# Two layers of group norm, eight-head attention and projection with residual

A Trainium2 kernel in raw Bass, and a series of changes to it. Each change is traced through the code, then its result is given.

The kernel runs 16 passes, two layers over eight images, and each pass normalises one image by groups, forms Q, K and V, runs eight heads of attention over 1024 positions, projects and adds the residual. The operands of the projections, the scores and the weighting of V are split into a high and a low float32r part; a product in the projections and the scores is three matmuls that accumulate in one PSUM bank. The sync engine issues all DMAs, among them the `stack` copies that move Q and K to the other half of the partitions. The gpsimd engine does splits and scaling, the scalar engine exponentials and copies, the vector engine statistics, low parts and sums, and the tensor engine matmuls and transposes. All ordering between engines comes from counting semaphores that never reset, several of which start with a credit, so each wait names a running total.

## The inputs

The reference program's inputs, by name, type and shape:

~~~text
x: float32 [8, 512, 32, 32]
L0_conv_norm_w: float32 [512]
L0_conv_norm_b: float32 [512]
L0_conv_qkv_w: float32 [1536, 512]
L0_conv_qkv_b: float32 [1536]
L0_conv_proj_w: float32 [512, 512]
L0_conv_proj_b: float32 [512]
L1_conv_norm_w: float32 [512]
L1_conv_norm_b: float32 [512]
L1_conv_proj_w: float32 [1536, 512]
L1_conv_proj_b: float32 [1536]
L1_conv_out_w: float32 [512, 512]
L1_conv_out_b: float32 [512]
~~~

## The kernel

This version passes the check below.

~~~python
from contextlib import ExitStack
import numpy as np
import concourse.bass as bass
from concourse import mybir
F32 = mybir.dt.float32
F32R = mybir.dt.float32r
I32 = mybir.dt.int32
ALU = mybir.AluOpType
ACT = mybir.ActivationFunctionType
AX = mybir.AxisListType
P = 128
B = 8
LAYERS = 2
C = 512
T = 1024
H = 8
D = C // H
KT = C // P
HALF = 512
NT = T // P
TILES = H * NT
PASSES = LAYERS * B
GROUP = 2 * P
GROUPS = TILES // 2
BLK = T // P
PAIRS = H // 2
PT_STEPS = 2 * NT
NORM_GROUPS = 32
EPS = 1e-5
SCALE = 1.0 / np.sqrt(D)
RSQRT_SEED = 0x5F3759DF
LO_CREDIT, SUM_CREDIT, SPLIT_CREDIT, OUT_CREDIT, PV_CREDIT, STORE_CREDIT = 2, 1, 4, 8, 1, 1
CHAIN = 20
LATER_QK_N = [3] * 12 + [2, 2, 2, 6]
LATER_QK = [sum(LATER_QK_N[m // 4 * 4:m]) for m in range(PT_STEPS)]
def build(nc, x, wqk, wv, wp, bqk, bv, bo, nw, nb, consts, out):
    mid = nc.dram_tensor("layer0_out", (B, C, T), F32, kind="Internal").ap()
    with ExitStack() as ctx:
        base = [(nc.sbuf_base + 63) // 64 * 64]
        def sb(name, shape, dt, at=None):
            size = int(np.prod(shape[1:])) * 4
            where = base[0] if at is None else at
            t = nc.alloc_sbuf_tensor_at(name, shape, dt, offset=where)
            if at is None:
                base[0] += (size + 31) // 32 * 32
            return t
        def sem(name):
            return ctx.enter_context(nc.semaphore(name))
        def f32(ap):
            return ap.bitcast(F32)
        wp_hi = sb("wp_hi", [P, KT, C], F32R)
        wp_at = base[0]
        wp_lo = sb("wp_lo", [P, KT, C], F32R)
        wp_raw = sb("wp_raw", [P, KT, C], F32, at=wp_at)
        pt_hi = sb("pt_hi", [P, 2, BLK, GROUP], F32R)
        pt_lo = sb("pt_lo", [P, 2, BLK, GROUP], F32R)
        wv_raw = [sb(f"wv_raw{s}", [P, C], F32) for s in range(2)]
        wqk_hi = [sb(f"wqk_hi{s}", [P, KT, P], F32R) for s in range(2)]
        wqk_at = [base[0] + s * KT * P * 4 for s in range(2)]
        wqk_lo = [sb(f"wqk_lo{s}", [P, KT, P], F32R) for s in range(2)]
        wqk_raw = [sb(f"wqk_raw{s}", [P, KT, P], F32, at=wqk_at[s]) for s in range(2)]
        xn_hi = sb("xn_hi", [P, KT, T], F32R)
        x_at = base[0]
        xn_lo = sb("xn_lo", [P, KT, T], F32R)
        x_raw = sb("x_raw", [P, KT, T], F32, at=x_at)
        qk = sb("qk", [P, T], F32)
        hi_st = [sb(f"hi_st{s}", [P, T], F32R) for s in range(2)]
        lo_st = [sb(f"lo_st{s}", [P, T], F32R) for s in range(2)]
        hi_sw = [sb(f"hi_sw{s}", [P, T], F32R) for s in range(2)]
        lo_sw = [sb(f"lo_sw{s}", [P, T], F32R) for s in range(2)]
        v_raw = sb("v_raw", [P, BLK, C], F32)
        v_st = [sb(f"v_st{s}", [P, BLK, 2 * D], F32R) for s in range(2)]
        attn = sb("attn", [P, T], F32)
        o_part = [sb(f"o_part{s}", [P, GROUP], F32) for s in range(2)]
        a_hi = sb("a_hi", [P, PAIRS, T], F32R)
        a_lo = sb("a_lo", [P, PAIRS, T], F32R)
        probs = [sb(f"probs{s}", [P, T], F32) for s in range(2)]
        stage = probs + [sb(f"stage{s}", [P, T], F32) for s in range(2)]
        const_sb = sb("const_sb", [P, 2 * P], F32)
        ident, group_mean = const_sb[:, 0:P], const_sb[:, P:2 * P]
        bqk_sb = sb("bqk_sb", [P, LAYERS * H], F32)
        bqk_sc = sb("bqk_sc", [P, LAYERS * H], F32)
        bo_sb = sb("bo_sb", [P, LAYERS * KT], F32)
        bv_sb = sb("bv_sb", [P, LAYERS * KT], F32)
        nw_sb = sb("nw_sb", [P, LAYERS * KT], F32)
        nb_sb = sb("nb_sb", [P, LAYERS * KT], F32)
        row_stats = sb("row_stats", [P, 16], F32)
        qk_scale = row_stats[:, 12:13]
        row_min, row_sum, row_rcp = (row_stats[:, 4 * n:4 * n + 4] for n in range(3))
        bn_part = sb("bn_part", [P, KT, 12], F32)
        bn = sb("bn", [P, KT, 2], F32)
        gmean = sb("gmean", [P, KT], F32)
        work = sb("work", [P, KT], F32)
        spread = sb("spread", [P, KT], F32)
        var_eps = sb("var_eps", [P, KT], F32)
        neg_half = sb("neg_half", [P, KT], F32)
        seed = sb("seed", [P, KT], I32)
        rstd_bits = sb("rstd_bits", [P, KT], I32)
        rstd = rstd_bits[:, :].bitcast(F32)
        norm_a = sb("norm_a", [P, KT], F32)
        norm_b = sb("norm_b", [P, KT], F32)
        scratch = sb("scratch", [P, 8], F32)
        assert base[0] <= nc.sbuf_usable_end, (base[0], nc.sbuf_usable_end)
        wv_hi = pt_hi[:, :, :, :].rearrange("p a b c -> p (a b c)")[:, 0:KT * C].rearrange("p (k n) -> p k n", k=KT)
        wv_lo = pt_lo[:, :, :, :].rearrange("p a b c -> p (a b c)")[:, 0:KT * C].rearrange("p (k n) -> p k n", k=KT)
        ps_s = ctx.enter_context(nc.psum_tensor("ps_s", [P, 2, T], F32))
        ps_t = ctx.enter_context(nc.psum_tensor("ps_t", [P, 2, HALF], F32))
        ps_o = ctx.enter_context(nc.psum_tensor("ps_o", [P, HALF], F32))
        ps_g = ctx.enter_context(nc.psum_tensor("ps_g", [P, HALF], F32))
        s_bank = [ps_s[:, n // 2, (n % 2) * HALF:(n % 2 + 1) * HALF] for n in range(4)]
        t_bank = [ps_t[:, n, :] for n in range(2)]
        o_bank, g_bank = ps_o[:, :], ps_g[:, :]
        stat_bank = t_bank[1]
        out_bank = s_bank + t_bank + [g_bank, o_bank]
        qk_bank = {0: s_bank[0:2], 1: s_bank[2:4]}
        v_bank = 2 * (t_bank + [g_bank, o_bank])
        const_loaded = sem("const_loaded")
        x_loaded = [sem(f"x_loaded{c}") for c in range(KT)]
        wqk_loaded = [sem(f"wqk_loaded{s}") for s in range(2)]
        wp_loaded = sem("wp_loaded")
        wv_loaded = [sem(f"wv_loaded{s}") for s in range(2)]
        stacked = [sem(f"stacked{s}") for s in range(2)]
        res_loaded = sem("res_loaded")
        res_loaded_p = sem("res_loaded_p")
        out_stored = sem("out_stored")
        wqk_hi_done = sem("wqk_hi_done")
        wqk_ready = sem("wqk_ready")
        wv_hi_done = sem("wv_hi_done")
        wv_ready = sem("wv_ready")
        wp_hi_done = sem("wp_hi_done")
        wp_ready = sem("wp_ready")
        xn_f32 = sem("xn_f32")
        xn_hi_done = sem("xn_hi_done")
        xn_ready = sem("xn_ready")
        qk_acc = sem("qk_acc")
        qk_evac = sem("qk_evac")
        qk_hi_done = sem("qk_hi_done")
        qk_split = sem("qk_split")
        v_acc = sem("v_acc")
        v_evac = sem("v_evac")
        v_hi_done = sem("v_hi_done")
        v_ready = sem("v_ready")
        scores_ready = sem("scores_ready")
        min_ready = sem("min_ready")
        exp_ready = sem("exp_ready")
        rcp_ready = sem("rcp_ready")
        probs_ready = sem("probs_ready")
        transposed = sem("transposed")
        hi_ready = sem("hi_ready")
        lo_ready = sem("lo_ready")
        pv_done = sem("pv_done")
        part_ready = sem("part_ready")
        attn_ready = sem("attn_ready")
        a_hi_done = sem("a_hi_done")
        a_ready = sem("a_ready")
        proj_acc = sem("proj_acc")
        out_ready = sem("out_ready")
        half_stat_ready = sem("half_stat_ready")
        stat_ready = sem("stat_ready")
        stat_sum = sem("stat_sum")
        chain = sem("chain")
        setup_done = sem("setup_done")
        waits_passed = sem("waits_passed")
        def within(value, low, high):
            return value.with_bounds(min_val=low, max_val=high)
        def next_pass(i):
            return within(i + 1 - (i + 1) // PASSES, 0, PASSES - 1)
        def lo_at(n, half):
            return 2 * n + half + 1 + LO_CREDIT
        def sum_at(g):
            return g + 1 + SUM_CREDIT
        def a_at(pair, k):
            return 4 * pair + k + 1 + SPLIT_CREDIT
        def pv_at(g):
            return g + 1 + PV_CREDIT
        def stored_before(i):
            return 64 * i + STORE_CREDIT
        def out_at(i, q):
            return 8 * i + q + 1 + OUT_CREDIT
        def wait_alone(eng, semaphore, value):
            eng.wait_ge(semaphore, value)
            eng.sem_inc(waits_passed, 1)
        block = ctx.enter_context(nc.Block())
        @block.sync
        def _(sp):
            def load_x(source, image):
                for c in range(KT):
                    sp.dma_start(x_raw[:, c, :], source[image, c * P:(c + 1) * P, :]).then_inc(x_loaded[c], 16)
            def load_wqk(row, s):
                sp.dma_start(wqk_raw[s][:, :, :], wqk[row, :, :, :]).then_inc(wqk_loaded[s], 16)
            def load_wv(layer, k):
                sp.dma_start(wv_raw[k % 2][:, :], wv[layer, k, :, :]).then_inc(wv_loaded[k % 2], 16)
            def load_wp(layer):
                sp.dma_start(wp_raw[:, :, :], wp[layer, :, :, :].rearrange("k p n -> p k n")).then_inc(wp_loaded, 16)
            def stack(hd, s):
                sp.wait_ge(qk_split, 2 * hd + 2)
                for swapped, straight in ((hi_sw, hi_st), (lo_sw, lo_st)):
                    sp.dma_start(f32(swapped[s][D:P, :]), f32(straight[s][0:D, :])).then_inc(stacked[s], 16)
                    sp.dma_start(f32(swapped[s][0:D, 0:HALF]), f32(straight[s][D:P, 0:HALF])).then_inc(stacked[s], 16)
            def load_res(i, o, done):
                with sp.If(i < B):
                    sp.dma_start(stage[o][:, :], x[within(i, 0, B - 1), o * P:(o + 1) * P, :]).then_inc(done, 16)
                with sp.Else():
                    sp.dma_start(stage[o][:, :], mid[within(i - B, 0, B - 1), o * P:(o + 1) * P, :]).then_inc(done, 16)
            load_x(x, 0)
            sp.dma_start(const_sb[:, :], consts).then_inc(const_loaded, 16)
            sp.dma_start(bqk_sb[:, :], bqk).then_inc(const_loaded, 16)
            sp.dma_start(bo_sb[:, :], bo).then_inc(const_loaded, 16)
            sp.dma_start(nw_sb[:, :], nw).then_inc(const_loaded, 16)
            sp.dma_start(nb_sb[:, :], nb).then_inc(const_loaded, 16)
            sp.dma_start(bv_sb[:, :], bv).then_inc(const_loaded, 16)
            load_wqk(0, 0)
            load_wqk(1, 1)
            for k in range(KT):
                if k >= 2:
                    sp.wait_ge(wv_ready, k - 1)
                load_wv(0, k)
            load_wp(0)
            with sp.Fori(0, PASSES) as i:
                layer = i // B
                nxt = within(i + 1 - (i + 1) // PASSES, 0, PASSES - 1)
                next_layer = within(nxt // B, 0, LAYERS - 1)
                hd0 = H * i
                sp.wait_ge(qk_acc, 2 * hd0 + 2)
                load_wqk(layer * H + 2, 0)
                stack(hd0, 0)
                with sp.Fori(0, PAIRS - 1) as p:
                    for e in range(2):
                        hh = 2 * p + e
                        wait_alone(sp, qk_acc, 2 * (hd0 + hh + 2))
                        if e == 0:
                            load_wqk(within(layer * H + hh + 3, 0, LAYERS * H - 1), 1)
                        else:
                            with sp.If(p < PAIRS - 2):
                                load_wqk(within(layer * H + hh + 3, 0, LAYERS * H - 1), 0)
                            with sp.Else():
                                load_wqk(next_layer * H, 0)
                        stack(hd0 + hh + 1, 1 - e)
                wait_alone(sp, qk_acc, 2 * (hd0 + H))
                with sp.If(nxt < B):
                    load_x(x, within(nxt, 0, B - 1))
                with sp.Else():
                    load_x(mid, within(nxt - B, 0, B - 1))
                load_wqk(next_layer * H + 1, 1)
                stack(hd0 + H - 1, 1)
                wait_alone(sp, out_stored, stored_before(i))
                load_res(i, 2, res_loaded)
                load_res(i, 3, res_loaded)
                for k in range(2):
                    sp.wait_ge(wv_ready, KT * i + k + 3)
                    load_wv(next_layer, k)
                wait_alone(sp, transposed, 2 * TILES * (i + 1))
                load_res(i, 0, res_loaded_p)
                load_res(i, 1, res_loaded_p)
                for k in range(2, KT):
                    sp.wait_ge(wv_ready, KT * (i + 1) + k - 1)
                    load_wv(next_layer, k)
                for o in range(KT):
                    wait_alone(sp, out_ready, out_at(i, 2 * o + 1))
                    with sp.If(i < B):
                        sp.dma_start(mid[within(i, 0, B - 1), o * P:(o + 1) * P, :], stage[o][:, :]).then_inc(out_stored, 16)
                    with sp.Else():
                        sp.dma_start(out[within(i - B, 0, B - 1), o * P:(o + 1) * P, :], stage[o][:, :]).then_inc(out_stored, 16)
                with sp.If(i < B):
                    with sp.If(i > B - 2):
                        load_wp(1)
            sp.wait_ge(out_stored, stored_before(PASSES))
        @block.gpsimd
        def _(pool):
            def split_wqk(hd, s, pair):
                wait_alone(pool, wqk_loaded[s], 16 * (pair + 1))
                nc.gpsimd.tensor_scalar(wqk_hi[s][:, :, :], wqk_raw[s][:, :, :], 1.0, 1.0, ALU.mult, ALU.mult).then_inc(wqk_hi_done, 1)
                pool.wait_ge(wqk_hi_done, hd + 1)
                nc.gpsimd.tensor_tensor(wqk_lo[s][:, :, :], wqk_raw[s][:, :, :], f32(wqk_hi[s][:, :, :]),
                                        ALU.subtract).then_inc(wqk_ready, 1)
            def split_wv(seq, k):
                wait_alone(pool, wv_loaded[k % 2], 16 * (2 * seq + k // 2 + 1))
                nc.gpsimd.tensor_scalar(wv_hi[:, k, :], wv_raw[k % 2][:, :], 1.0, 1.0, ALU.mult, ALU.mult).then_inc(wv_hi_done, 1)
                pool.wait_ge(wv_hi_done, KT * seq + k + 1)
                nc.gpsimd.tensor_tensor(wv_lo[:, k, :], wv_raw[k % 2][:, :], f32(wv_hi[:, k, :]),
                                        ALU.subtract).then_inc(wv_ready, 1)
            def split_wp(layer, k):
                wait_alone(pool, wp_loaded, 16 * (layer + 1))
                nc.gpsimd.tensor_scalar(wp_hi[:, k, :], wp_raw[:, k, :], 1.0, 1.0, ALU.mult, ALU.mult).then_inc(wp_hi_done, 1)
                pool.wait_ge(wp_hi_done, KT * layer + k + 1)
                nc.gpsimd.tensor_tensor(wp_lo[:, k, :], wp_raw[:, k, :], f32(wp_hi[:, k, :]),
                                        ALU.subtract).then_inc(wp_ready, 1)
            def split_qk(hd, s, half):
                cols = slice(half * HALF, (half + 1) * HALF)
                wait_alone(pool, qk_evac, 2 * hd + half + 1)
                nc.gpsimd.tensor_scalar(hi_st[s][:, cols], qk[:, cols], 1.0, 1.0, ALU.mult, ALU.mult).then_inc(qk_hi_done, 1)
                pool.wait_ge(qk_hi_done, 2 * hd + half + 1)
                nc.gpsimd.tensor_tensor(lo_st[s][:, cols], qk[:, cols], f32(hi_st[s][:, cols]),
                                        ALU.subtract).then_inc(qk_split, 1)
            def v_low(hd, hh, s):
                pool.wait_ge(v_hi_done, hd + 1)
                nc.gpsimd.tensor_tensor(v_st[s][:, :, D:2 * D], v_raw[:, :, bass.ds(hh * D, D)],
                                        f32(v_st[s][:, :, 0:D]), ALU.subtract).then_inc(v_ready, 1)
            def normalise(n, m):
                wait_alone(pool, rcp_ready, n + 1)
                nc.gpsimd.tensor_scalar(probs[m % 2][:, :], probs[m % 2][:, :], row_rcp[:, m % 4:m % 4 + 1], 1.0,
                                        ALU.mult, ALU.mult).then_inc(probs_ready, 1)
            def x_normalise(seq, c):
                if c == 0:
                    wait_alone(pool, chain, CHAIN * (seq + 1))
                nc.gpsimd.tensor_scalar(x_raw[:, c, :], x_raw[:, c, :], norm_a[:, c:c + 1], norm_b[:, c:c + 1],
                                        ALU.mult, ALU.add).then_inc(xn_f32, 1)
            nc.gpsimd.memset(scratch[:, 4:6], 0.0).then_inc(a_ready, SPLIT_CREDIT)
            nc.gpsimd.memset(scratch[:, 6:8], 0.0).then_inc(out_stored, STORE_CREDIT)
            split_wqk(0, 0, 0)
            for c in range(KT):
                x_normalise(0, c)
            for k in range(KT):
                split_wv(0, k)
            split_wqk(1, 1, 0)
            def attn_split(pair, p, k):
                cols = slice(k * GROUP, (k + 1) * GROUP)
                src = attn[:, cols].rearrange("p (o t) -> p o t", o=1)
                hi, lo = a_hi[:, bass.ds(p, 1), cols], a_lo[:, bass.ds(p, 1), cols]
                pool.wait_ge(attn_ready, sum_at(8 * pair + 4 + k))
                pool.wait_ge(a_hi_done, 4 * pair + k + 1)
                nc.gpsimd.tensor_tensor(lo, src, f32(hi), ALU.subtract).then_inc(a_ready, 1)
            def pair_steps(i, p, last):
                pair = PAIRS * i + p
                tile = TILES * i + PT_STEPS * p
                for e in range(2):
                    hh = 2 * p + e
                    hd = H * i + hh
                    for j in range(NT):
                        m = NT * e + j
                        if j == 1 and not (last and e == 1):
                            split_qk(hd + 1, 1 - e, 1)
                        if j == 3 and not (last and e == 1):
                            v_low(hd + 1, hh + 1, 1 - e)
                        if e == 1 and j in (5, 7):
                            attn_split(pair, p, (j - 5) // 2)
                        if j == 4 + e and not (last and e == 1):
                            split_wqk(hd + 3, 1 - e, pair + 1 + e)
                        if j == 6 and not last:
                            pool.wait_ge(scores_ready, tile + NT * (e + 1))
                            split_qk(hd + 2, e, 0)
                        if not (last and m + 2 >= PT_STEPS):
                            normalise(tile + m + 2, m + 2)
                attn_split(pair, p, 2)
                if last:
                    pool.wait_ge(pv_done, pv_at(8 * pair + 7))
                    split_wv(i + 1, 0)
                attn_split(pair, p, 3)
                if last:
                    split_wv(i + 1, 1)
                    for c in range(KT):
                        x_normalise(i + 1, c)
                    for k in range(2, KT):
                        split_wv(i + 1, k)
            with pool.Fori(0, PASSES) as i:
                hd0 = H * i
                split_qk(hd0, 0, 0)
                split_qk(hd0, 0, 1)
                split_wqk(hd0 + 2, 0, PAIRS * i + 1)
                with pool.If(i - B * (i // B) < 1):
                    for k in range(KT):
                        split_wp(i // B, k)
                split_qk(hd0 + 1, 1, 0)
                normalise(TILES * i, 0)
                normalise(TILES * i + 1, 1)
                v_low(hd0, 0, 0)
                with pool.Fori(0, PAIRS - 1) as p:
                    pair_steps(i, p, False)
                pair_steps(i, PAIRS - 1, True)
        @block.scalar
        def _(act):
            def evac_qk(hd, col, half, bank, before):
                if before:
                    act.wait_ge(qk_split, 2 * hd + half - 1)
                wait_alone(act, qk_acc, 2 * hd + half + 1)
                nc.scalar.activation(qk[:, half * HALF:(half + 1) * HALF], bank, ACT.Identity,
                                     bias=bqk_sc[:, bass.ds(col, 1)], scale=qk_scale[:, :]).then_inc(qk_evac, 1)
            def v_high(hd, hh, s, groups):
                if groups is not None:
                    act.wait_ge(pv_done, pv_at(groups - 1))
                nc.scalar.copy(v_st[s][:, :, 0:D], v_raw[:, :, bass.ds(hh * D, D)]).then_inc(v_hi_done, 1)
            def exponential(n, m, old):
                act.wait_ge(min_ready, n + 1)
                if old is not None:
                    act.wait_ge(transposed, old)
                nc.scalar.activation(probs[m % 2][:, :], ps_s[:, m % 2, :], ACT.Exp, bias=row_min[:, m % 4:m % 4 + 1],
                                     scale=-1.0, accum_out=row_sum[:, m % 4:m % 4 + 1]).then_inc(exp_ready, 1)
            def high_part(n, m, half):
                act.wait_ge(transposed, 2 * n + half + 1)
                nc.scalar.copy(pt_hi[:, m // 2 % 2, 4 * half:4 * half + 4, (m % 2) * P:(m % 2 + 1) * P],
                               ps_t[:, half, :].rearrange("p (b t) -> p b t", b=4)).then_inc(hi_ready, 1)
            def other_half(g, k):
                src, dst = (slice(D, P), slice(0, D)) if k < 4 else (slice(0, D), slice(D, P))
                act.wait_ge(pv_done, pv_at(g))
                nc.scalar.copy(o_part[k % 2][dst, :], ps_o[src, 0:GROUP]).then_inc(part_ready, 1)
            def x_high(seq, c):
                act.wait_ge(xn_f32, KT * seq + c + 1)
                nc.scalar.copy(xn_hi[:, c, :], x_raw[:, c, :]).then_inc(xn_hi_done, 1)
            def attn_high(pair, p, k):
                cols = slice(k * GROUP, (k + 1) * GROUP)
                act.wait_ge(attn_ready, sum_at(8 * pair + 4 + k))
                nc.scalar.copy(a_hi[:, bass.ds(p, 1), cols],
                               attn[:, cols].rearrange("p (o t) -> p o t", o=1)).then_inc(a_hi_done, 1)
            for c in range(KT):
                x_high(0, c)
            act.wait_ge(setup_done, 2)
            def pair_steps(i, p, last):
                pair = PAIRS * i + p
                tile = TILES * i + PT_STEPS * p
                col = (i // B) * H
                for e in range(2):
                    hh = 2 * p + e
                    hd = H * i + hh
                    for j in range(NT):
                        m = NT * e + j
                        if not last and m >= 4 and m % 2 == 0:
                            other_half(8 * pair + m // 2 - 2, m // 2 - 2)
                        high_part(tile + m, m, 0)
                        high_part(tile + m, m, 1)
                        if m == PT_STEPS - 1 or last and m >= 3 and m % 2 == 1:
                            other_half(8 * pair + (m - 3) // 2, (m - 3) // 2)
                        if not (last and m + 2 >= PT_STEPS):
                            exponential(tile + m + 2, m + 2, 2 * (tile + m) + 2)
                        if j in (3, 7) and not last:
                            evac_qk(hd + 2, col + hh + 2, j // 4, g_bank, True)
                        if j == 2 and not (last and e == 1):
                            v_high(hd + 1, hh + 1, 1 - e, 4 * hd)
                        if e == 1 and j in (4, 6):
                            attn_high(pair, p, (j - 4) // 2)
                attn_high(pair, p, 2)
                other_half(8 * pair + 7, 7)
                attn_high(pair, p, 3)
                if last:
                    for c in range(KT):
                        x_high(i + 1, c)
            with act.Fori(0, PASSES) as i:
                hd0 = H * i
                col = (i // B) * H
                evac_qk(hd0, col, 0, qk_bank[0][0], False)
                evac_qk(hd0, col, 1, qk_bank[0][1], False)
                evac_qk(hd0 + 1, col + 1, 0, qk_bank[1][0], True)
                evac_qk(hd0 + 1, col + 1, 1, qk_bank[1][1], True)
                act.wait_ge(out_stored, stored_before(i))
                exponential(TILES * i, 0, None)
                exponential(TILES * i + 1, 1, None)
                act.wait_ge(v_evac, 8 * i + 8)
                v_high(hd0, 0, 0, None)
                with act.Fori(0, PAIRS - 1) as p:
                    pair_steps(i, p, False)
                pair_steps(i, PAIRS - 1, True)
        @block.vector
        def _(dve):
            def smallest(n, m):
                dve.wait_ge(scores_ready, n + 1)
                nc.vector.tensor_reduce(row_min[:, m % 4:m % 4 + 1], ps_s[:, m % 2, :], AX.X, ALU.min).then_inc(min_ready, 1)
            def reciprocal(n, m):
                dve.wait_ge(exp_ready, n + 1)
                nc.vector.reciprocal(row_rcp[:, m % 4:m % 4 + 1], row_sum[:, m % 4:m % 4 + 1]).then_inc(rcp_ready, 1)
            def low_part(n, m, half):
                dve.wait_ge(hi_ready, 2 * n + half + 1)
                place = (slice(None), m // 2 % 2, slice(4 * half, 4 * half + 4), slice((m % 2) * P, (m % 2 + 1) * P))
                nc.vector.tensor_tensor(pt_lo[place], ps_t[:, half, :].rearrange("p (b t) -> p b t", b=4),
                                        f32(pt_hi[place]), ALU.subtract).then_inc(lo_ready, 1)
            def add_halves(pair, lay, p, k):
                rows = slice(0, D) if k < 4 else slice(D, P)
                cols = slice((k % 4) * GROUP, (k % 4 + 1) * GROUP)
                dve.wait_ge(part_ready, 8 * pair + k + 1)
                if k < 4:
                    dve.wait_ge(a_ready, a_at(pair - 1, k))
                nc.vector.scalar_tensor_tensor(out=attn[rows, cols], in0=ps_o[rows, 0:GROUP],
                                               scalar=bv_sb[rows, bass.ds(lay * KT + p, 1)], in1=o_part[k % 2][rows, :],
                                               op0=ALU.add, op1=ALU.add).then_inc(attn_ready, 1)
            def half_stats(seq, c):
                dve.wait_ge(x_loaded[c], 16 * (seq + 1))
                nc.vector.bn_stats(bn_part[:, c, 0:6], x_raw[:, c, 0:HALF])
                nc.vector.bn_stats(bn_part[:, c, 6:12], x_raw[:, c, HALF:T]).then_inc(half_stat_ready, 1)
            def channel_stats(seq, c):
                wait_alone(dve, half_stat_ready, KT * seq + c + 1)
                nc.vector.bn_aggr(bn[:, c, :], bn_part[:, c, :]).then_inc(stat_ready, 1)
            def link(ins, seq, k):
                ins.then_inc(chain, 1)
                dve.wait_ge(chain, CHAIN * seq + k)
            def group_spread(seq):
                dve.wait_ge(stat_sum, 2 * seq + 1)
                link(nc.vector.tensor_copy(gmean[:, :], stat_bank[:, 0:KT]), seq, 1)
                link(nc.vector.tensor_tensor(work[:, :], bn[:, :, 0], gmean[:, :], ALU.subtract), seq, 2)
                link(nc.vector.tensor_tensor(work[:, :], work[:, :], work[:, :], ALU.mult), seq, 3)
                link(nc.vector.tensor_tensor(spread[:, :], work[:, :], bn[:, :, 1], ALU.add), seq, 4)
            def norm_coefs(seq, lay):
                dve.wait_ge(stat_sum, 2 * seq + 2)
                link(nc.vector.tensor_scalar(var_eps[:, :], stat_bank[:, KT:2 * KT], EPS, None, ALU.add), seq, 5)
                link(nc.vector.tensor_scalar(neg_half[:, :], var_eps[:, :], -0.5, None, ALU.mult), seq, 6)
                link(nc.vector.tensor_scalar(seed[:, :], var_eps[:, :].bitcast(I32), 1, None,
                                             ALU.logical_shift_right), seq, 7)
                link(nc.vector.tensor_scalar(rstd_bits[:, :], seed[:, :], -1.0, float(RSQRT_SEED),
                                             ALU.mult, ALU.add), seq, 8)
                for it in range(3):
                    link(nc.vector.tensor_tensor(work[:, :], rstd, rstd, ALU.mult), seq, 9 + 3 * it)
                    link(nc.vector.tensor_tensor(work[:, :], work[:, :], neg_half[:, :], ALU.mult), seq, 10 + 3 * it)
                    link(nc.vector.scalar_tensor_tensor(out=rstd, in0=work[:, :], scalar=1.5, in1=rstd,
                                                        op0=ALU.add, op1=ALU.mult), seq, 11 + 3 * it)
                link(nc.vector.tensor_tensor(norm_a[:, :], rstd, nw_sb[:, bass.ds(lay * KT, KT)], ALU.mult), seq, 18)
                link(nc.vector.tensor_tensor(work[:, :], gmean[:, :], norm_a[:, :], ALU.mult), seq, 19)
                nc.vector.tensor_tensor(norm_b[:, :], nb_sb[:, bass.ds(lay * KT, KT)], work[:, :],
                                        ALU.subtract).then_inc(chain, 1)
            def x_low(seq, c):
                dve.wait_ge(xn_hi_done, KT * seq + c + 1)
                nc.vector.tensor_tensor(xn_lo[:, c, :], x_raw[:, c, :], f32(xn_hi[:, c, :]),
                                        ALU.subtract).then_inc(xn_ready, 1)
            def evac_v(i, b):
                dve.wait_ge(v_acc, 8 * i + b + 1)
                nc.vector.tensor_copy(v_raw[:, b, :], v_bank[b]).then_inc(v_evac, 1)
            def output(i, lay, q):
                o, cols = q // 2, slice((q % 2) * HALF, (q % 2 + 1) * HALF)
                dve.wait_ge(proj_acc, 8 * i + q + 1)
                dve.wait_ge(res_loaded_p if o < 2 else res_loaded, 32 * (i + 1))
                nc.vector.scalar_tensor_tensor(out=stage[o][:, cols], in0=out_bank[q],
                                               scalar=bo_sb[:, bass.ds(lay * KT + o, 1)], in1=stage[o][:, cols],
                                               op0=ALU.add, op1=ALU.add).then_inc(out_ready, 1)
            nc.vector.memset(scratch[:, 0:1], 0.0).then_inc(lo_ready, LO_CREDIT)
            nc.vector.memset(scratch[:, 1:2], 0.0).then_inc(attn_ready, SUM_CREDIT)
            nc.vector.memset(scratch[:, 2:3], 0.0).then_inc(out_ready, OUT_CREDIT)
            nc.vector.memset(scratch[:, 3:4], 0.0).then_inc(pv_done, PV_CREDIT)
            nc.vector.memset(qk_scale[0:D, :], -SCALE)
            nc.vector.memset(qk_scale[D:P, :], 1.0).then_inc(setup_done, 1)
            for c in range(KT):
                half_stats(0, c)
                if c > 0:
                    channel_stats(0, c - 1)
            channel_stats(0, KT - 1)
            group_spread(0)
            dve.wait_ge(const_loaded, 16 * 6)
            norm_coefs(0, 0)
            dve.wait_ge(setup_done, 1)
            nc.vector.tensor_scalar(bqk_sc[:, :], bqk_sb[:, :], qk_scale[:, :], None, ALU.mult).then_inc(setup_done, 1)
            for c in range(KT):
                x_low(0, c)
            def pair_steps(i, lay, p, last):
                pair = PAIRS * i + p
                tile = TILES * i + PT_STEPS * p
                for m in range(PT_STEPS):
                    if not last and m >= 4 and m % 2 == 0:
                        add_halves(pair, lay, p, m // 2 - 2)
                    if not (last and m + 2 >= PT_STEPS):
                        smallest(tile + m + 2, m + 2)
                    low_part(tile + m, m, 0)
                    low_part(tile + m, m, 1)
                    if m == PT_STEPS - 1 or last and m >= 3 and m % 2 == 1:
                        add_halves(pair, lay, p, (m - 3) // 2)
                    if not (last and m + 2 >= PT_STEPS):
                        reciprocal(tile + m + 2, m + 2)
                    if last and m == PT_STEPS - 2:
                        half_stats(i + 1, 0)
                if last:
                    for c in range(1, KT):
                        half_stats(i + 1, c)
                        channel_stats(i + 1, c - 1)
                    channel_stats(i + 1, KT - 1)
                    group_spread(i + 1)
                add_halves(pair, lay, p, 7)
            with dve.Fori(0, PASSES) as i:
                lay = i // B
                for b in range(4):
                    evac_v(i, b)
                for m in range(2):
                    smallest(TILES * i + m, m)
                    evac_v(i, 4 + 2 * m)
                    reciprocal(TILES * i + m, m)
                    evac_v(i, 5 + 2 * m)
                with dve.Fori(0, PAIRS - 1) as p:
                    pair_steps(i, lay, p, False)
                pair_steps(i, lay, PAIRS - 1, True)
                norm_coefs(i + 1, within(next_pass(i) // B, 0, LAYERS - 1))
                for q in range(3):
                    output(i, lay, q)
                for c in range(KT):
                    x_low(i + 1, c)
                for q in range(3, 8):
                    output(i, lay, q)
        @block.tensor
        def _(pe):
            def mac(bank, stat, mov, n, first, last):
                hi_lo = ((0, 0), (0, 1), (1, 0))[n % 3]
                return nc.tensor.matmul(bank, stat[hi_lo[0]](n // 3), mov[hi_lo[1]](n // 3), start=first, stop=last)
            def qk_part(half, bank, s, lo, hi):
                stat = (lambda k: wqk_hi[s][:, k, :], lambda k: wqk_lo[s][:, k, :])
                mov = tuple((lambda k, xn=xn: xn[:, k, half * HALF:(half + 1) * HALF]) for xn in (xn_hi, xn_lo))
                for n in range(lo, hi):
                    mm = mac(bank, stat, mov, n, n == 0, n == 3 * KT - 1)
                if hi == 3 * KT:
                    mm.then_inc(qk_acc, 1)
            def values(b, lo=0, hi=3 * KT):
                stat = tuple((lambda k, xn=xn: xn[:, k, b * P:(b + 1) * P]) for xn in (xn_hi, xn_lo))
                mov = (lambda k: wv_hi[:, k, :], lambda k: wv_lo[:, k, :])
                for n in range(lo, hi):
                    mm = mac(v_bank[b], stat, mov, n, n == 0, n == 3 * KT - 1)
                if hi == 3 * KT:
                    mm.then_inc(v_acc, 1)
            def project(q, lo, hi):
                o, half = q // 2, q % 2
                stat = tuple((lambda k, w=w: w[:, k, o * P:(o + 1) * P]) for w in (wp_hi, wp_lo))
                mov = tuple((lambda k, a=a: a[:, k, half * HALF:(half + 1) * HALF]) for a in (a_hi, a_lo))
                for n in range(lo, hi):
                    mm = mac(out_bank[q], stat, mov, n, n == 0, n == 3 * KT - 1)
                if hi == 3 * KT:
                    mm.then_inc(proj_acc, 1)
            def scores(m, s):
                tile = slice((m % NT) * P, (m % NT + 1) * P)
                top, low = slice(0, D), slice(D, P)
                first, second = slice(0, HALF), slice(HALF, T)
                for n, (q, k) in enumerate(((0, 0), (1, 0), (0, 1))):
                    nc.tensor.matmul(ps_s[:, m % 2, first], (hi_st, lo_st)[q][s][top, tile],
                                     (hi_sw, lo_sw)[k][s][top, first], start=n == 0, stop=n == 2)
                    mm = nc.tensor.matmul(ps_s[:, m % 2, second], (hi_sw, lo_sw)[q][s][low, tile],
                                          (hi_st, lo_st)[k][s][low, second], start=n == 0, stop=n == 2)
                mm.then_inc(scores_ready, 1)
            def transpose(n, m):
                pe.wait_ge(probs_ready, n + 1)
                for half in range(2):
                    pe.wait_ge(lo_ready, lo_at(n - 1, half))
                    for b in range(4):
                        mm = nc.tensor.transpose(ps_t[:, half, b * P:(b + 1) * P],
                                                 probs[m % 2][:, (4 * half + b) * P:(4 * half + b + 1) * P], ident)
                    mm.then_inc(transposed, 1)
            def weigh(tile, g, hd, k, lo, hi):
                if lo == 0:
                    pe.wait_ge(attn_ready, sum_at(g - 1))
                    pe.wait_ge(v_ready, hd + 1)
                    pe.wait_ge(lo_ready, lo_at(tile + 2 * k + 1, 1))
                for b in range(lo, hi):
                    v = v_st[k // 4][:, b, :]
                    nc.tensor.matmul(ps_o[:, 0:GROUP], v, pt_hi[:, k % 2, b, :], start=(b == 0), stop=False)
                    mm = nc.tensor.matmul(ps_o[:, 0:GROUP], v, pt_lo[:, k % 2, b, :], start=False, stop=(b == BLK - 1))
                if hi == BLK:
                    mm.then_inc(pv_done, 1)
            def group_average(seq, what, cols):
                nc.tensor.matmul(stat_bank[:, cols], group_mean, what, start=True, stop=True).then_inc(stat_sum, 1)
            def average_means(seq):
                pe.wait_ge(stat_ready, KT * (seq + 1))
                group_average(seq, bn[:, :, 0], slice(0, KT))
            def average_spreads(seq):
                pe.wait_ge(chain, CHAIN * seq + 4)
                group_average(seq, spread[:, :], slice(KT, 2 * KT))
            pe.wait_ge(const_loaded, 16 * 6)
            average_means(0)
            average_spreads(0)
            def later_qk(i, m, hd, e, j):
                if m == 0:
                    pe.wait_ge(v_evac, 8 * i + 8)
                if j == 0:
                    pe.wait_ge(wqk_ready, hd + 3)
                if j % 4 == 0:
                    pe.wait_ge(qk_evac, 2 * (hd + 2) + j // 4)
                qk_part(j // 4, g_bank, e, LATER_QK[m], LATER_QK[m] + LATER_QK_N[m])
            def pair_steps(i, p, last):
                pair = PAIRS * i + p
                tile = TILES * i + PT_STEPS * p
                for e in range(2):
                    hh = 2 * p + e
                    hd = H * i + hh
                    for j in range(NT):
                        m = NT * e + j
                        if not (last and m + 2 >= PT_STEPS):
                            pe.wait_ge(exp_ready, tile + m + 1)
                            s = (m + 2) // NT % 2
                            if j == NT - 2:
                                pe.wait_ge(stacked[s], 64 * (4 * i + p + 1 + e))
                            scores(m + 2, s)
                        elif m == PT_STEPS - 2:
                            pe.wait_ge(exp_ready, tile + m + 1)
                            project(0, 0, 3)
                        else:
                            project(0, 3, 6)
                        transpose(tile + m, m)
                        if not last and m < PT_STEPS - 1:
                            later_qk(i, m, hd, e, j)
                        if last and m == 0:
                            pe.wait_ge(wp_ready, KT * (i // B + 1))
                            pe.wait_ge(qk_evac, 2 * H * (i + 1))
                            pe.wait_ge(a_ready, a_at(PAIRS * i + 1, 3))
                            project(6, 0, 6)
                        if last and m == 1:
                            pe.wait_ge(a_ready, a_at(PAIRS * i + 2, 3))
                            project(6, 6, 9)
                        if m >= 2:
                            k = (m - 2) // 2
                            weigh(tile, 8 * pair + k, H * i + 2 * p + k // 4, k, 4 * (m % 2), 4 * (m % 2) + 4)
                        if not last and m == PT_STEPS - 1:
                            later_qk(i, m, hd, e, j)
            with pe.Fori(0, PASSES) as i:
                hd0 = H * i
                pe.wait_ge(wqk_ready, hd0 + 1)
                for half in range(2):
                    pe.wait_ge(out_ready, out_at(i - 1, half))
                    for k in range(KT):
                        if half == 0:
                            pe.wait_ge(xn_ready, KT * i + k + 1)
                        qk_part(half, qk_bank[0][half], 0, 3 * k, 3 * k + 3)
                for b in range(4):
                    pe.wait_ge(out_ready, out_at(i - 1, 4 + b))
                    for k in range(KT):
                        if b == 0:
                            pe.wait_ge(wv_ready, KT * i + k + 1)
                        values(b, 3 * k, 3 * k + 3)
                pe.wait_ge(wqk_ready, hd0 + 2)
                for half in range(2):
                    qk_part(half, qk_bank[1][half], 1, 0, 3 * KT)
                pe.wait_ge(stacked[0], 64 * (4 * i + 1))
                scores(0, 0)
                for b in (4, 5):
                    pe.wait_ge(v_evac, 8 * i + b - 3)
                    values(b)
                pe.wait_ge(qk_evac, 2 * hd0 + 4)
                scores(1, 0)
                for b in (6, 7):
                    pe.wait_ge(v_evac, 8 * i + b - 3)
                    values(b)
                wait_alone(pe, v_evac, 8 * i + 6)
                with pe.Fori(0, PAIRS - 1) as p:
                    pair_steps(i, p, False)
                    pair = PAIRS * i + p
                    weigh(TILES * i + PT_STEPS * p, 8 * pair + 7, H * i + 2 * p + 1, 7, 0, BLK)
                pair_steps(i, PAIRS - 1, True)
                pe.wait_ge(exp_ready, TILES * (i + 1))
                project(0, 6, 9)
                for q in (1, 2):
                    project(q, 0, 9)
                weigh(TILES * i + PT_STEPS * (PAIRS - 1), GROUPS * (i + 1) - 1, H * i + H - 1, 7, 0, BLK)
                wait_alone(pe, lo_ready, lo_at(TILES * (i + 1) - 1, 1))
                average_means(i + 1)
                project(3, 0, 9)
                average_spreads(i + 1)
                project(4, 0, 9)
                pe.wait_ge(a_ready, a_at(PAIRS * i + 3, 3))
                for q in range(5):
                    project(q, 9, 12)
                pe.wait_ge(chain, CHAIN * (i + 2))
                project(5, 0, 12)
                project(6, 9, 12)
                project(7, 0, 12)
def kernel(**inputs):
    import concourse.bacc as bacc
    from concourse.bass_utils import run_bass_kernel_spmd
    def both(name0, name1):
        return np.stack([np.asarray(inputs["L0_conv_" + name0]), np.asarray(inputs["L1_conv_" + name1])])
    def columns(a):
        return np.ascontiguousarray(a.reshape(-1, P).T)
    qkv = both("qkv_w", "proj_w").reshape(LAYERS, H, 3, D, C)
    qkv_b = both("qkv_b", "proj_b").reshape(LAYERS, H, 3, D)
    proj = both("proj_w", "out_w")
    group = np.zeros((P, P), np.float32)
    per = C // NORM_GROUPS
    for g in range(P // per):
        group[g * per:(g + 1) * per, g * per:(g + 1) * per] = 1.0 / per
    wqk = qkv[:, :, 0:2].reshape(LAYERS * H, P, KT, P).transpose(0, 3, 2, 1)
    arrays = {
        "x": np.asarray(inputs["x"]).reshape(B, C, T),
        "wqk": wqk,
        "wv": qkv[:, :, 2].reshape(LAYERS, C, KT, P).transpose(0, 2, 3, 1),
        "wp": proj.reshape(LAYERS, C, KT, P).transpose(0, 2, 3, 1),
        "bqk": columns(qkv_b[:, :, 0:2].reshape(LAYERS, H * P)),
        "bv": columns(qkv_b[:, :, 2].reshape(LAYERS, C)),
        "bo": columns(both("proj_b", "out_b")),
        "nw": columns(both("norm_w", "norm_w")),
        "nb": columns(both("norm_b", "norm_b")),
        "consts": np.concatenate([np.eye(P, dtype=np.float32), group], axis=1),
    }
    arrays = {n: np.ascontiguousarray(a) for n, a in arrays.items()}
    nc = bacc.Bacc("TRN2", target_bir_lowering=False, num_devices=1)
    args = [nc.dram_tensor("in_" + n, a.shape, mybir.dt.from_np(a.dtype), kind="ExternalInput").ap()
            for n, a in arrays.items()]
    out = nc.dram_tensor("out", (B, C, T), F32, kind="ExternalOutput").ap()
    build(nc, *args, out)
    r = run_bass_kernel_spmd(nc, [{"in_" + n: a for n, a in arrays.items()}], core_ids=[0])
    return r.results[0]["out"].reshape(B, C, 32, 32)
~~~

## The check

Each version is built for the chip and then run in the instruction-level simulator with its race detector on. The run must end, and the outputs must be finite and agree with the reference within bounds. A version can fail by a data race (a PSUM bank conflict among them), a semaphore race, a deadlock, NaN or inf, wrong values, a read of memory that it has not written, or a refusal by the build. The simulator fills memory that was never written with NaN and refuses most reads of bytes that still belong to an earlier tile.

## Change 1, to the kernel above

~~~diff
--- before.py
+++ after.py
@@ -573,8 +573,9 @@
                 norm_coefs(i + 1, within(next_pass(i) // B, 0, LAYERS - 1))
                 for q in range(3):
                     output(i, lay, q)
-                for c in range(KT):
-                    x_low(i + 1, c)
+                with dve.If(i < PASSES - 1):
+                    for c in range(KT):
+                        x_low(i + 1, c)
                 for q in range(3, 8):
                     output(i, lay, q)
         @block.tensor
@@ -641,7 +642,7 @@
             def average_spreads(seq):
                 pe.wait_ge(chain, CHAIN * seq + 4)
                 group_average(seq, spread[:, :], slice(KT, 2 * KT))
-            pe.wait_ge(const_loaded, 16 * 6)
+            pe.wait_ge(const_loaded, 16 * 3)
             average_means(0)
             average_spreads(0)
             def later_qk(i, m, hd, e, j):
~~~

The change puts the vector engine's in-loop `x_low` calls under `dve.If(i < PASSES - 1)` and lowers the tensor engine's opening wait on `const_loaded` from 96 to 48. Two things are to be checked: whether every wait on `xn_ready` is still met without the last pass's `x_low` calls, and whether `const_loaded` at 48 means that `const_sb` has fully landed before `average_means(0)` reads `group_mean`.

`x_low` adds one to `xn_ready` per chunk: four before the loop and four from each pass with `i < PASSES - 1`, passes 0 to 14, so 4 + 60 = 64. The tensor engine's `pe.wait_ge(xn_ready, KT * i + k + 1)` reaches 4 * 15 + 4 = 64 in pass 15. The skipped calls served a seventeenth pass, so this place holds.

The sync engine issues six DMAs on `const_loaded` with no wait between them, the one into `const_sb` first, and each adds 16. The Trainium skill, on the page "DMA: Bandwidth & Descriptors", states that the 16 arrives as single steps from engines that finish independently, and that DMAs in flight on one semaphore fill each other's count.

The five later loads can bring up to 80, so 48 can be reached while part of `const_sb` is still on its way. `average_means(0)` then waits only on `stat_ready`, which follows from `x_loaded`. Its matmul can read `group_mean` before it lands: the wait on `const_loaded` is a race.

Verdict: it fails with a semaphore race.

Result: the version failed with a semaphore race.

~~~text
SemaphoreRace: PE (I-2929) waits for semaphore $100 const_loaded >= 48, which can be met by SP (I-113) (incremented it to 16), SP (I-114) (incremented it to 32), SP (I-115) (incremented it to 48) and also by SP (I-116) (incremented it to 64), SP (I-117) (incremented it to 80), SP (I-118) (incremented it to 96): on hardware the wait may pass after either.
~~~

## Change 2, to the kernel above

~~~diff
--- before.py
+++ after.py
@@ -64,10 +64,10 @@
         xn_lo = sb("xn_lo", [P, KT, T], F32R)
         x_raw = sb("x_raw", [P, KT, T], F32, at=x_at)
         qk = sb("qk", [P, T], F32)
-        hi_st = [sb(f"hi_st{s}", [P, T], F32R) for s in range(2)]
-        lo_st = [sb(f"lo_st{s}", [P, T], F32R) for s in range(2)]
-        hi_sw = [sb(f"hi_sw{s}", [P, T], F32R) for s in range(2)]
-        lo_sw = [sb(f"lo_sw{s}", [P, T], F32R) for s in range(2)]
+        q_st = [sb(f"q_st{s}", [P, T], F32R) for s in range(2)]
+        kh_st = [sb(f"kh_st{s}", [P, T], F32R) for s in range(2)]
+        kl_st = [sb(f"kl_st{s}", [P, T], F32R) for s in range(2)]
+        q2_st = [sb(f"q2_st{s}", [P, T], F32R) for s in range(2)]
         v_raw = sb("v_raw", [P, BLK, C], F32)
         v_st = [sb(f"v_st{s}", [P, BLK, 2 * D], F32R) for s in range(2)]
         attn = sb("attn", [P, T], F32)
@@ -119,6 +119,7 @@
         wqk_loaded = [sem(f"wqk_loaded{s}") for s in range(2)]
         wp_loaded = sem("wp_loaded")
         wv_loaded = [sem(f"wv_loaded{s}") for s in range(2)]
+        q_moved = sem("q_moved")
         stacked = [sem(f"stacked{s}") for s in range(2)]
         res_loaded = sem("res_loaded")
         res_loaded_p = sem("res_loaded_p")
@@ -194,9 +195,12 @@
                 sp.dma_start(wp_raw[:, :, :], wp[layer, :, :, :].rearrange("k p n -> p k n")).then_inc(wp_loaded, 16)
             def stack(hd, s):
                 sp.wait_ge(qk_split, 2 * hd + 2)
-                for swapped, straight in ((hi_sw, hi_st), (lo_sw, lo_st)):
-                    sp.dma_start(f32(swapped[s][D:P, :]), f32(straight[s][0:D, :])).then_inc(stacked[s], 16)
-                    sp.dma_start(f32(swapped[s][0:D, 0:HALF]), f32(straight[s][D:P, 0:HALF])).then_inc(stacked[s], 16)
+                sp.dma_start(f32(q_st[s][0:D, :]), f32(kh_st[s][0:D, :])).then_inc(q_moved, 16)
+                sp.dma_start(f32(q_st[s][D:P, :]), f32(kl_st[s][0:D, :])).then_inc(q_moved, 16)
+                sp.dma_start(f32(q2_st[s][D:P, :]), f32(kh_st[s][0:D, :])).then_inc(q_moved, 16)
+                sp.wait_ge(q_moved, 48 * (hd + 1))
+                sp.dma_start(f32(kh_st[s][0:D, :]), f32(kh_st[s][D:P, :])).then_inc(stacked[s], 16)
+                sp.dma_start(f32(kl_st[s][0:D, 0:HALF]), f32(kl_st[s][D:P, 0:HALF])).then_inc(stacked[s], 16)
             def load_res(i, o, done):
                 with sp.If(i < B):
                     sp.dma_start(stage[o][:, :], x[within(i, 0, B - 1), o * P:(o + 1) * P, :]).then_inc(done, 16)
@@ -288,9 +292,9 @@
             def split_qk(hd, s, half):
                 cols = slice(half * HALF, (half + 1) * HALF)
                 wait_alone(pool, qk_evac, 2 * hd + half + 1)
-                nc.gpsimd.tensor_scalar(hi_st[s][:, cols], qk[:, cols], 1.0, 1.0, ALU.mult, ALU.mult).then_inc(qk_hi_done, 1)
+                nc.gpsimd.tensor_scalar(kh_st[s][:, cols], qk[:, cols], 1.0, 1.0, ALU.mult, ALU.mult).then_inc(qk_hi_done, 1)
                 pool.wait_ge(qk_hi_done, 2 * hd + half + 1)
-                nc.gpsimd.tensor_tensor(lo_st[s][:, cols], qk[:, cols], f32(hi_st[s][:, cols]),
+                nc.gpsimd.tensor_tensor(kl_st[s][:, cols], qk[:, cols], f32(kh_st[s][:, cols]),
                                         ALU.subtract).then_inc(qk_split, 1)
             def v_low(hd, hh, s):
                 pool.wait_ge(v_hi_done, hd + 1)
@@ -608,11 +612,11 @@
                 tile = slice((m % NT) * P, (m % NT + 1) * P)
                 top, low = slice(0, D), slice(D, P)
                 first, second = slice(0, HALF), slice(HALF, T)
-                for n, (q, k) in enumerate(((0, 0), (1, 0), (0, 1))):
-                    nc.tensor.matmul(ps_s[:, m % 2, first], (hi_st, lo_st)[q][s][top, tile],
-                                     (hi_sw, lo_sw)[k][s][top, first], start=n == 0, stop=n == 2)
-                    mm = nc.tensor.matmul(ps_s[:, m % 2, second], (hi_sw, lo_sw)[q][s][low, tile],
-                                          (hi_st, lo_st)[k][s][low, second], start=n == 0, stop=n == 2)
+                for cols in (first, second):
+                    nc.tensor.matmul(ps_s[:, m % 2, cols], q_st[s][:, tile], kh_st[s][:, cols], start=True, stop=False)
+                nc.tensor.matmul(ps_s[:, m % 2, first], q_st[s][top, tile], kl_st[s][top, first], start=False, stop=True)
+                mm = nc.tensor.matmul(ps_s[:, m % 2, second], q2_st[s][low, tile], kl_st[s][low, second],
+                                      start=False, stop=True)
                 mm.then_inc(scores_ready, 1)
             def transpose(n, m):
                 pe.wait_ge(probs_ready, n + 1)
@@ -664,7 +668,7 @@
                             pe.wait_ge(exp_ready, tile + m + 1)
                             s = (m + 2) // NT % 2
                             if j == NT - 2:
-                                pe.wait_ge(stacked[s], 64 * (4 * i + p + 1 + e))
+                                pe.wait_ge(stacked[s], 32 * (4 * i + p + 1 + e))
                             scores(m + 2, s)
                         elif m == PT_STEPS - 2:
                             pe.wait_ge(exp_ready, tile + m + 1)
@@ -705,7 +709,7 @@
                 pe.wait_ge(wqk_ready, hd0 + 2)
                 for half in range(2):
                     qk_part(half, qk_bank[1][half], 1, 0, 3 * KT)
-                pe.wait_ge(stacked[0], 64 * (4 * i + 1))
+                pe.wait_ge(stacked[0], 32 * (4 * i + 1))
                 scores(0, 0)
                 for b in (4, 5):
                     pe.wait_ge(v_evac, 8 * i + b - 3)
~~~

The change re-lays the score operands as `q_st`, `kh_st`, `kl_st` and `q2_st`, so that `scores` issues four matmuls, and moves K over Q in place after a `q_moved` wait. Two things are to be checked: whether `q_moved` covers every read of rows `0:D` before `stack` overwrites them, and whether `stacked` at 32 per head covers everything `scores` reads.

`stack` puts three DMAs on `q_moved`, two reading `kh_st[s][0:D, :]` and one `kl_st[s][0:D, :]`: 48 per head. `sp.wait_ge(q_moved, 48 * (hd + 1))` stands in the same call and heads are stacked in order, so the value is everything issued so far and only three full landings meet it. The `kl_st` subtraction also reads those rows, and `qk_split` at `2 * hd + 2` covers it. Both overwriting DMAs come after both waits.

Those two add 32. A slot takes four heads a pass, so `32 * (4 * i + 1)` and `32 * (4 * i + p + 1 + e)` are the full totals through the head about to be scored. Reaching them implies `q_moved`, hence `q_st` and `q2_st`, and `qk_split`, hence rows `D:P`. `scores` leaves `kl_st[0:D, HALF:T]` unread.

The slot's next split follows `pool.wait_ge(scores_ready, tile + NT * (e + 1))`, or at a pass's start `qk_evac`, whose matmuls follow the old scores on the tensor engine. No later head's increments or writes come early.

Verdict: it passes the check.

Result: the version passed the check.

## Change 3, to the kernel above

~~~diff
--- before.py
+++ after.py
@@ -705,7 +705,7 @@
                 pe.wait_ge(wqk_ready, hd0 + 2)
                 for half in range(2):
                     qk_part(half, qk_bank[1][half], 1, 0, 3 * KT)
-                pe.wait_ge(stacked[0], 64 * (4 * i + 1))
+                pe.wait_ge(stacked[0], 32 * (4 * i + 1))
                 scores(0, 0)
                 for b in (4, 5):
                     pe.wait_ge(v_evac, 8 * i + b - 3)
~~~

The change lowers the tensor engine's wait before `scores(0, 0)` at the head of each pass from `64 * (4 * i + 1)` to `32 * (4 * i + 1)` on `stacked[0]`. Two things are to be checked: whether that count in the first pass means all four `stack` DMAs have landed in `hi_sw[0]` and `lo_sw[0]`, and whether in later passes it exceeds what earlier heads left.

`stack(hd0, 0)` issues four DMAs, two into `hi_sw[0]` and two into `lo_sw[0]`, each with `.then_inc(stacked[s], 16)` and no wait between them, so a head brings 64. In the first pass the wait asks for 32 * 1 = 32. The Trainium skill, on the page "DMA: Bandwidth & Descriptors", states that each 16 is posted in single steps by separate engines and that DMAs in flight on one semaphore fill each other's count. Any two of the four, or parts of all four, make 32. `scores(0, 0)` follows directly and reads both `hi_sw[0]` and `lo_sw[0]`, so it can read rows that no DMA has yet filled. The wait is a race over which DMAs met it.

Slot 0 takes heads 0, 2, 4 and 6 of a pass, 4 * 64 = 256. Before pass `i` it holds 256 * i, against a wait for 128 * i + 32. In pass 1 that is 256 against 160, already met before the new head is stacked. This second fault comes a whole pass after the first.

Verdict: it fails with a semaphore race.

Result: the version failed with a semaphore race.

~~~text
SemaphoreRace: PE (I-3081) waits for semaphore $110 stacked0 >= 32, which can be met by SP (I-152) (incremented it to 16), SP (I-153) (incremented it to 32) and also by SP (I-154) (incremented it to 48), SP (I-155) (incremented it to 64): on hardware the wait may pass after either.
~~~

## Change 4, to the kernel above

~~~diff
--- before.py
+++ after.py
@@ -664,7 +664,7 @@
                             pe.wait_ge(exp_ready, tile + m + 1)
                             s = (m + 2) // NT % 2
                             if j == NT - 2:
-                                pe.wait_ge(stacked[s], 64 * (4 * i + p + 1 + e))
+                                pe.wait_ge(stacked[s], 32 * (4 * i + p + 1 + e))
                             scores(m + 2, s)
                         elif m == PT_STEPS - 2:
                             pe.wait_ge(exp_ready, tile + m + 1)
~~~

The change lowers the wait on `stacked[s]` in the tensor engine's `pair_steps`, taken at `j == NT - 2`, from 64 to 32 per head. Two things are to be checked: whether the new count shows that all four `stack` DMAs for the coming head have landed before `scores(m + 2, s)`, and whether any other wait orders those DMAs before its reads of `hi_sw[s]` and `lo_sw[s]`.

The wait is first taken at `i` 0, `p` 0, `e` 0, `j` 6, where `m + 2` is 8 and `s` is 1; its value is 32 * 1 = 32. Head 1 is the first in slot 1, and its `stack` call issues four DMAs of 16 each, two into `hi_sw[1]` and two into `lo_sw[1]`, with no wait between them: 64 in all. The Trainium skill, on the page "DMA: Bandwidth & Descriptors", says that an intermediate count does not tell which bytes have landed. Two DMAs, or a mixture of all four, meet 32.

The wait before it, `pe.wait_ge(exp_ready, tile + m + 1)`, counts exponentials of head 0, made from slot 0. `sp.wait_ge(qk_split, 2 * hd + 2)` orders the splits before the DMAs are issued, and says nothing of their landing. `scores(8, 1)` can thus read `hi_sw[1]` or `lo_sw[1]` unfilled: the wait on `stacked[1]` is a race.

At `e` 1 the value is 64 on slot 0, which head 0 alone has already left there. That second fault comes eight steps later.

Verdict: it fails with a semaphore race.

Result: the version failed with a semaphore race.

~~~text
SemaphoreRace: PE (I-3419) waits for semaphore $111 stacked1 >= 32, which can be met by SP (I-187) (incremented it to 16), SP (I-188) (incremented it to 32) and also by SP (I-189) (incremented it to 48), SP (I-190) (incremented it to 64): on hardware the wait may pass after either.
~~~

## Change 5, to the kernel above

~~~diff
--- before.py
+++ after.py
@@ -252,9 +252,10 @@
                 wait_alone(sp, transposed, 2 * TILES * (i + 1))
                 load_res(i, 0, res_loaded_p)
                 load_res(i, 1, res_loaded_p)
-                for k in range(2, KT):
-                    sp.wait_ge(wv_ready, KT * (i + 1) + k - 1)
-                    load_wv(next_layer, k)
+                with sp.If(i < PASSES - 1):
+                    for k in range(2, KT):
+                        sp.wait_ge(wv_ready, KT * (i + 1) + k - 1)
+                        load_wv(next_layer, k)
                 for o in range(KT):
                     wait_alone(sp, out_ready, out_at(i, 2 * o + 1))
                     with sp.If(i < B):
@@ -276,6 +277,8 @@
             def split_wv(seq, k):
                 wait_alone(pool, wv_loaded[k % 2], 16 * (2 * seq + k // 2 + 1))
                 nc.gpsimd.tensor_scalar(wv_hi[:, k, :], wv_raw[k % 2][:, :], 1.0, 1.0, ALU.mult, ALU.mult).then_inc(wv_hi_done, 1)
+                wv_low(seq, k)
+            def wv_low(seq, k):
                 pool.wait_ge(wv_hi_done, KT * seq + k + 1)
                 nc.gpsimd.tensor_tensor(wv_lo[:, k, :], wv_raw[k % 2][:, :], f32(wv_hi[:, k, :]),
                                         ALU.subtract).then_inc(wv_ready, 1)
@@ -308,8 +311,10 @@
             nc.gpsimd.memset(scratch[:, 4:6], 0.0).then_inc(a_ready, SPLIT_CREDIT)
             nc.gpsimd.memset(scratch[:, 6:8], 0.0).then_inc(out_stored, STORE_CREDIT)
             split_wqk(0, 0, 0)
-            for c in range(KT):
-                x_normalise(0, c)
+            wait_alone(pool, chain, CHAIN)
+            for c in (0, 2):
+                nc.gpsimd.tensor_scalar(x_raw[:, c, :], x_raw[:, c, :], norm_a[:, c:c + 1], norm_b[:, c:c + 1],
+                                        ALU.mult, ALU.add).then_inc(xn_f32, 2)
             for k in range(KT):
                 split_wv(0, k)
             split_wqk(1, 1, 0)
~~~

The change skips the last pass's `load_wv` for `k` 2 and 3, factors `wv_low` out of `split_wv`, and replaces the opening `x_normalise` calls by two operations that each add 2 to `xn_f32`. Two things are to be checked: whether every `wv_loaded` wait in `split_wv` still has its load, and whether each chunk of `x_raw` is normalised before `x_high(0, c)` reads it.

`load_wv` adds 16 to `wv_loaded[k % 2]`, so slot 0 is fed by `k` 0 and 2. The loads before the loop bring it to 32, passes 0 to 14 add 32 each for 512, and pass 15 now issues only `k` 0: 528. The gpsimd engine's `pair_steps` for the last pair still runs `split_wv(i + 1, k)` for `k` 2 and 3 in every pass. With `seq` 16, `k` 0 waits for 16 * 33 = 528 and passes; `k` 2 waits for 16 * (32 + 1 + 1) = 544. The sync engine has gone past its `sp.If(i < PASSES - 1)` and has no load left to issue, so the gpsimd engine stays at that wait and the program cannot end: a deadlock.

At the opening, chunks 0 and 2 each add 2 to `xn_f32`. `x_high(0, 1)` waits for 2, met by chunk 0, and copies `x_raw[:, 1, :]` unnormalised; chunk 3 fares alike at 4. This second fault spoils image 0's values, which are compared only after a run has ended, so the deadlock is met first.

Verdict: it deadlocks.

Result: the version deadlocked.

~~~text
DeadlockException: Deadlock detected!
simulate(): machine quiescent with 5 timeline(s) still parked — deadlock:
  The program has branches, so an instruction said to be still to come may never run.
  Core 0: PL is stuck at I-1116 (EventSemaphore, just before kernel.py:279): wv_loaded0 (Sem108) is 528 and must be >= 544. Everything found on this core that adds to it has run; SP I-437 (DMACopy, kernel.py:192) is the last in program order.
  Core 0: PE is stuck at I-4609 (EventSemaphore): barrier_Pool_Activation_PE_DVE_SP_release (Sem97) is 0 and must be >= 1. PL I-4616 (EventSemaphore) would add 4, but comes 13 instructions after I-1116, where PL is stuck.
[cut]
~~~
